# Four graph neural network layers with edge gathers and node normalization

A Trainium2 kernel in raw Bass, and a series of changes to it. Each change is traced through the code, then its result is given.

The kernel alternates node phases, which work on 7 blocks of 7 node tiles with `PE`, `V` and `A`, most of them storing tables through `SP`, with edge passes over 220 groups of four 128-edge items. In an edge pass `SP` loads indices, `G` gathers table rows into one of four slots, `V` builds selection matrices in `sel`, and `PE` multiplies them with the messages so that `V` can add the sums into `acc`. `pipeline` emits the stages of a pass with fixed lags, eight steps unrolled in front, a loop over four slots, and a tail. Explicit semaphores order the engines: in the stages of an edge pass most waits compute a count from the group number `g.n` or the slot round `g.i`, and the `g.old` guards leave out waits on groups that do not exist. `Phase.end` closes a phase with barriers around the clearing of its semaphores.

## The inputs

The reference program's inputs, by name, type and shape:

~~~text
x: float32 [6250, 128]
src: int32 [106250]
dst: int32 [106250]
edge_attr_3: float32 [106250, 3]
edge_attr_64: float32 [106250, 64]
edge_weight: float32 [106250]
L0_gnn_virt_h: float32 [1, 128]
L0_gnn_virt_edge_index: int32 [2, 1]
L0_gnn_Wq: float32 [128, 128]
L0_gnn_bq: float32 [128]
L0_gnn_Wk: float32 [128, 128]
L0_gnn_bk: float32 [128]
L0_gnn_Wv: float32 [128, 128]
L0_gnn_bv: float32 [128]
L1_gnn_W1n: float32 [128, 128]
L1_gnn_b1n: float32 [128]
L1_gnn_W2n: float32 [128, 128]
L1_gnn_b2n: float32 [128]
L1_gnn_W1e: float32 [64, 128]
L1_gnn_b1e: float32 [128]
L1_gnn_W2e: float32 [128, 128]
L1_gnn_b2e: float32 [128]
L1_gnn_gin_eps: float32 []
L1_gnn_rms_w: float32 [128]
L2_gnn_W_up0: float32 [32, 32]
L2_gnn_W_up1: float32 [32, 32]
L2_gnn_mlp_w0: float32 [8, 64]
L2_gnn_mlp_b0: float32 [64]
L2_gnn_mlp_w1: float32 [64, 64]
L2_gnn_mlp_b1: float32 [64]
L2_gnn_mlp_w2: float32 [64, 128]
L2_gnn_mlp_b2: float32 [128]
L2_gnn_W_out0: float32 [64, 32]
L2_gnn_W_out1: float32 [64, 32]
L3_gnn_W_src: float32 [128, 128]
L3_gnn_b_src: float32 [128]
L3_gnn_W_dst: float32 [128, 128]
L3_gnn_b_dst: float32 [128]
L3_gnn_W_v: float32 [128, 128]
L3_gnn_b_v: float32 [128]
~~~

## The kernel

This version passes the check below. Parts that the changes do not touch are left out, as marked.

~~~python
from contextlib import ExitStack
import concourse.bass as bass
from concourse import mybir
P = 128
N_NODES = 6250
N_EDGES = 106250
D = 128
N_TILES = -(-N_NODES // P)
N_CHUNKS = -(-N_EDGES // P)
GROUP = 4
SLOTS = 4
N_GROUPS = -(-(N_CHUNKS + N_TILES - 1) // (GROUP * SLOTS)) * SLOTS
N_ITEMS = GROUP * N_GROUPS
ITEM_TILES = -(-N_ITEMS // P)
ITEMS_PAD = ITEM_TILES * P
BLOCK = 7
N_BLOCKS = N_TILES // BLOCK
assert N_BLOCKS * BLOCK == N_TILES
FULL_TILES = N_NODES // P
REST = N_NODES - FULL_TILES * P
HEADS0, HDIM0 = 8, 16
ED = 64
MUL, NB, RH = 32, 8, 64
SQ3 = 3.0 ** 0.5
AVG = 16.0
FAR = 1 << 20
LOW = -3.0e38
LN_EPS = 1e-5
RMS_EPS = 1.1920929e-07
F32 = mybir.dt.float32
I32 = mybir.dt.int32
ALU = mybir.AluOpType
ACT = mybir.ActivationFunctionType
AX = mybir.AxisListType
DVE_ENGINE = mybir.EngineType.DVE
PE_ENGINE = mybir.EngineType.PE
SP_ENGINE = mybir.EngineType.SP
ds = bass.ds
CLIPPED = "the setup clips tiles and chunks to their tables"
# ... lines 40 to 43 left out
ACC_W = max(W0, W1, W2, W3)
class Counter:
    def __init__(self, sem, by=1):
        self.sem, self.by, self.at, self.per, self.round = sem, by, 0, 0, 0
    def did(self, instruction):
        instruction.then_inc(self.sem, self.by)
        self.at += self.by
        return self, self.at
def wait(engine, *marks):
    last = {}
    for counter, at in marks:
        last[counter] = max(at, last.get(counter, 0))
    for counter, at in last.items():
        engine.wait_ge(counter.sem, counter.round * counter.per + at)
def rounds(nc, counters, engines, n, body, ready):
    for c in counters:
        c.at = c.per = c.round = 0
# ... lines 61 to 63 left out
    with nc.Fori(1, n) as b:
        for c in counters:
            c.round, c.at = b, 0
        for e in engines:
            for c in counters:
                if c.per:
                    e.wait_ge(c.sem, b * c.per)
            e.wait_ge(ready, 1)
        body(b)
    for c in counters:
        assert c.at == c.per
class Phase(ExitStack):
    def __init__(self, nc, tag):
        super().__init__()
        self.nc, self.tag, self.sems = nc, tag, []
    def sb(self, name, shape, dt=F32):
        return self.enter_context(self.nc.sbuf_tensor(f"{self.tag}_{name}", shape, dt))
    def sem(self, name):
        self.sems.append(self.nc.alloc_semaphore(f"{self.tag}_{name}"))
        return self.sems[-1]
    def end(self):
        self.nc.all_engine_barrier()
        self.nc.clear_and_free_semaphores(self.sems)
        self.nc.all_engine_barrier()
class Group:
    def __init__(self, i, slot):
        self.i, self.slot, self.n = i, slot, i * SLOTS + slot
        self.r2 = slot % 2
        self.old = lambda k: not isinstance(self.n, int) or self.n >= k
def pipeline(nc, stages):
    depth = max(lag for lag, _ in stages)
    assert depth <= SLOTS
    def step(i, v):
        for lag, fn in stages:
            u = v - lag
            g = Group(i + u // SLOTS, u % SLOTS)
            if isinstance(g.n, int) and not 0 <= g.n < N_GROUPS:
                continue
            fn(g)
    for s in range(2 * SLOTS):
        step(s // SLOTS, s % SLOTS)
    with nc.Fori(2, N_GROUPS // SLOTS) as i:
        for v in range(SLOTS):
            step(i, v)
    for s in range(N_GROUPS, N_GROUPS + depth):
        step(s // SLOTS, s % SLOTS)
def build(nc, a):
    PE, V, A, G, SP = nc.tensor, nc.vector, nc.scalar, nc.gpsimd, nc.sync
    ENGINES = (PE, V, A, G, SP)
    root = ExitStack()
    def dram(name, shape, dt=F32):
        return nc.dram_tensor(name, shape, dt).ap()
# ... lines 116 to 120 left out
    rhat_d = dram("rhat_d", [P, ITEMS_PAD, 3])
    reset_d = dram("reset_d", [ITEMS_PAD // GROUP, GROUP * P])
    emb_d = dram("emb_d", [ITEMS_PAD // 2, NB, 2, P])
    kv_t = dram("kv_t", [N_TILES * P, 2 * D])
    x1_t = dram("x1_t", [N_TILES * P, D + 1])
    up_t = dram("up_t", [N_TILES * P, D])
    fs_t = dram("fs_t", [N_TILES * P, D])
    fsv_t = dram("fsv_t", [N_TILES * P, 2 * D])
    def by_tile(table):
        return table.rearrange("(t p) d -> p t d", p=P)
    def sb(ctx, name, shape, dt=F32):
        return ctx.enter_context(nc.sbuf_tensor(name, shape, dt))
    x = sb(root, "x", [P, N_TILES, D])
    acc = sb(root, "acc", [P, N_TILES, ACC_W])
    ident = sb(root, "ident", [P, P])
    node_iota = sb(root, "node_iota", [P, P])
    ones_row = sb(root, "ones_row", [1, P])
    tile_of = sb(root, "tile_of", [1, ITEMS_PAD], I32)
    bank = [root.enter_context(nc.psum_tensor(f"bank{i}", [P, 512], F32)) for i in range(8)]
    def counters(ctx):
        return lambda name, by=1: Counter(ctx.sem(name), by)
# ... lines 142 to 323 left out
    def node_phase(tag, body, weights=()):
        with Phase(nc, tag) as ctx:
            k = NodePhase(ctx)
            k.load(weights(ctx, k) if weights else [])
            body_fn = body(ctx, k)
            V.memset(k.small[:], 0.0).then_inc(k.ready, 1)
            V.wait_ge(k.ready, 1)
            rounds(nc, k.all, (PE, V, A), N_BLOCKS, body_fn, k.ready)
            for e in ENGINES:
                for c in k.all:
                    e.wait_ge(c.sem, c.per * N_BLOCKS)
            ctx.end()
    class NodePhase:
        def __init__(self, ctx):
            self.ctx, self.sb, self.ready = ctx, ctx.sb, ctx.sem("ready")
            make = counters(ctx)
            self.pe, self.v, self.act = make("pe"), make("v"), make("act")
            self.out = make("out", 16)
            self.w = make("w", 16)
            self.prep = make("prep")
            self.all = [self.pe, self.v, self.act, self.out]
            self.small = ctx.sb("small", [P, 4, BLOCK])
            self.square = ctx.sb("square", [P, BLOCK, D])
        def load(self, pairs):
            for to, of in pairs:
                self.w.did(SP.dma_start(to, of))
            if pairs:
                for e in ENGINES:
                    wait(e, (self.w, self.w.at))
        def prepare(self, engine, instruction):
            wait(engine, self.prep.did(instruction))
        def prepared(self):
            for e in ENGINES:
                wait(e, (self.prep, self.prep.at))
        def then(self, engine, *marks):
            wait(engine, *marks)
            engine.wait_ge(self.ready, 1)
        def transpose(self, of, to, ready, banks):
            wait(PE, *ready)
            done = []
            for n, (lo, hi) in enumerate(((0, 4), (4, BLOCK))):
                for j in range(lo, hi):
                    m = PE.transpose(bank[banks[n]][:, (j - lo) * P:(j - lo + 1) * P], of[:, j, :], ident[:])
                m = self.pe.did(m)
                wait(A, m)
                done.append(self.act.did(A.activation(
                    to[:, lo:hi, :], bank[banks[n]][:, 0:(hi - lo) * P].rearrange("p (t d) -> p t d", d=P),
                    ACT.Copy)))
            return done
        def project(self, pairs, ready, banks):
            wait(PE, *ready)
            out = []
            for n, (lo, hi) in enumerate(((0, 4), (4, BLOCK))):
                for j in range(lo, hi):
                    for k, (xt, w) in enumerate(pairs):
                        m = PE.matmul(bank[banks[n]][:, (j - lo) * P:(j - lo + 1) * P], xt[:, j, :], w,
                                      start=(k == 0), stop=(k == len(pairs) - 1))
                out.append((slice(lo, hi), bank[banks[n]][:, 0:(hi - lo) * P].rearrange("p (t d) -> p t d", d=P),
                            self.pe.did(m)))
            return out
        def moment(self, of, ready, eps, col):
            wait(A, *ready)
            m = self.act.did(A.activation(self.square[:], of, ACT.Square))
            wait(V, m)
# ... lines 388 to 395 left out
            return m
        def layernorm(self, z, to, ready):
            wait(V, *ready)
            m = self.v.did(V.tensor_reduce(self.small[:, 0, :], z, AX.X, ALU.add))
            wait(V, m)
            m = self.v.did(V.tensor_scalar(self.small[:, 0, :], self.small[:, 0, :], 1.0 / D, None, ALU.mult))
            wait(V, m)
            m = self.v.did(V.tensor_tensor(z, z, spread(self.small[:, 0, :]), ALU.subtract))
            m = self.moment(z, [m], LN_EPS, 1)
            wait(V, m)
            return self.v.did(V.tensor_tensor(to, z, spread(self.small[:, 1, :]), ALU.mult))
    def spread(col, width=D):
        return col.unsqueeze(2).to_broadcast([P, col.shape[1], width])
    def tiles_of(row):
        return row.unsqueeze(1).to_broadcast([P, BLOCK, row.shape[1]])
    def vec_row(v):
        return v.rearrange("(a n) -> a n", a=1).to_broadcast([P, v.shape[0]])
    def vec_col(v):
        return v.rearrange("(n a) -> n a", a=1)
    def project0(queries):
        def weights(ctx, k):
            k.wqkv, k.bqkv = k.sb("w3", [P, 3 * D]), k.sb("b3", [P, 3 * D])
            pairs = []
            for n, name in enumerate(("k", "v", "q")):
                pairs.append((k.wqkv[:, n * D:(n + 1) * D], a[f"L0_gnn_W{name}"]))
                pairs.append((k.bqkv[:, n * D:(n + 1) * D], vec_row(a[f"L0_gnn_b{name}"])))
            return pairs
        def make(ctx, k):
            xin, xt, kv = k.sb("xin", [P, BLOCK, D]), k.sb("xt", [P, BLOCK, D]), k.sb("kv", [P, BLOCK, 2 * D])
            def body(b):
                own = ds(b * BLOCK, BLOCK)
                m = k.act.did(A.activation(xin[:], x[:, own, :], ACT.Copy))
                ready = k.transpose(xin, xt, [m], (0, 1))
                done = project3(k, xt, ready, k.wqkv, k.bqkv, kv, queries[:, own, :])
                k.then(SP, *done)
                k.out.did(SP.dma_start(by_tile(kv_t)[:, own, :], kv[:]))
            return body
        node_phase("proj0", make, weights)
    def project3(k, xt, ready, w, bias, first, rest):
        wait(PE, *ready)
        done = []
        for j in range(BLOCK):
            b = 2 + j % 6
            if j >= 6:
                wait(PE, done[2 * (j - 6) + 1])
            m = k.pe.did(PE.matmul(bank[b][:, 0:3 * D], xt[:, j, :], w[:], start=True, stop=True))
            wait(V, m)
            done.append(k.v.did(V.tensor_tensor(first[:, j, :], bank[b][:, 0:2 * D], bias[:, 0:2 * D], ALU.add)))
            done.append(k.v.did(V.tensor_tensor(rest[:, j, :], bank[b][:, 2 * D:3 * D], bias[:, 2 * D:3 * D],
                                                ALU.add)))
        return done
    def after0(inv_root_deg):
        def make(ctx, k):
            z, t1 = k.sb("z", [P, BLOCK, D]), k.sb("t1", [P, BLOCK, D + 1])
            zs = k.sb("zs", [P, 2, BLOCK, HEADS0])
            def body(b):
# ... lines 452 to 461 left out
                for j in range(BLOCK):
                    m = k.v.did(V.tensor_tensor(
                        z[:, j, :].rearrange("p (h c) -> p h c", h=HEADS0),
                        acc[:, ds(b * BLOCK + j, 1), 0:D].rearrange("p a (h c) -> p (a h) c", h=HEADS0),
                        spread(zs[:, 1, j, :], HDIM0), ALU.mult))
                wait(V, m, mi)
                m = k.v.did(V.tensor_tensor(z[:], z[:], x[:, own, :], ALU.add))
                m = k.layernorm(z[:], x[:, own, :], [m])
                wait(V, m)
                k.v.did(V.tensor_tensor(t1[:, :, 0:D], x[:, own, :], spread(k.small[:, 2, :]), ALU.mult))
                m = k.v.did(V.tensor_copy(t1[:, :, D:D + 1], k.small[:, 2, :].unsqueeze(2)))
                k.then(SP, m)
                k.out.did(SP.dma_start(by_tile(x1_t)[:, own, :], t1[:]))
            return body
        node_phase("after0", make)
    def after1(inv_root_deg):
        def weights(ctx, k):
            k.w2e, k.w1n, k.w2n, k.up = (k.sb(n, [P, D]) for n in ("w2e", "w1n", "w2n", "up"))
            k.b2e, k.b2n, k.rms = (k.sb(n, [P, D]) for n in ("b2e", "b2n", "rms"))
            k.b1n, k.eps = k.sb("b1n", [P, 1]), k.sb("eps", [P, 1])
            k.prepare(G, G.memset(k.up[:], 0.0))
            k.prepared()
            pairs = [(k.w2e[:], a["L1_gnn_W2e"]), (k.w1n[:], a["L1_gnn_W1n"]), (k.w2n[:], a["L1_gnn_W2n"]),
                     (k.b2e[:], vec_row(a["L1_gnn_b2e"])), (k.b2n[:], vec_row(a["L1_gnn_b2n"])),
                     (k.rms[:], vec_row(a["L1_gnn_rms_w"])), (k.b1n[:], vec_col(a["L1_gnn_b1n"])),
                     (k.eps[:], a["gin_eps"].to_broadcast([P, 1])),
                     (k.up[0:MUL, 0:MUL], a["L2_gnn_W_up0"])]
            pairs += [(k.up[MUL + c:P:3, MUL + MUL * c:2 * MUL + MUL * c], a["L2_gnn_W_up1"]) for c in range(3)]
            return pairs
        def make(ctx, k):
# ... lines 492 to 495 left out
            def body(b):
# ... lines 497 to 506 left out
                for part, ps, done in k.project([(ht, k.w2e[:])], ready, (2, 3)):
                    wait(V, m, done)
                    ms = k.v.did(V.tensor_tensor(z[:, part, :], z[:, part, :], ps, ALU.add))
                wait(V, ms)
# ... lines 511 to 514 left out
                ready = k.transpose(h, ht, [m], (0, 1))
                wait(PE, *ready)
                hid = []
                for n, (lo, hi) in enumerate(((0, 4), (4, BLOCK))):
# ... lines 519 to 523 left out
                m = None
                for part, ps, done in k.project([(h, k.w2n[:])], hid, (2, 3)):
                    wait(V, done)
                    ms = k.v.did(V.tensor_tensor(z[:, part, :], ps, x1[:, part, :], ALU.add))
                wait(V, ms)
                m = k.v.did(V.tensor_tensor(z[:], z[:], tiles_of(k.b2n[:]), ALU.add))
                m = k.moment(z[:], [m], RMS_EPS, 2)
                wait(V, m)
                m = k.v.did(V.tensor_tensor(z[:], z[:], spread(k.small[:, 2, :]), ALU.mult))
                wait(V, m)
                m = k.v.did(V.tensor_tensor(z[:], z[:], tiles_of(k.rms[:]), ALU.mult))
                wait(V, m)
                m = k.v.did(V.tensor_tensor(z[:], z[:], x1[:], ALU.add))
                m = k.layernorm(z[:], h[:], [m])
                k.then(A, m)
                mx = k.act.did(A.activation(x[:, own, :], h[:], ACT.Copy))
                ready = k.transpose(h, ht, [m], (0, 1))
                out = []
                for part, ps, done in k.project([(ht, k.up[:])], ready, (2, 3)):
                    wait(V, done)
                    out.append(k.v.did(V.tensor_copy(t2[:, part, :], ps)))
                k.then(SP, *out)
                k.out.did(SP.dma_start(by_tile(up_t)[:, own, :], t2[:]))
            return body
        node_phase("after1", make, weights)
    def after2(at_dst):
        def weights(ctx, k):
            k.raw = k.sb("raw", [P, 2, MUL])
            k.wo = k.sb("wo", [P, 2, D])
            k.w3, k.b3 = k.sb("w3", [P, 3 * D]), k.sb("b3", [P, 3 * D])
            k.prepare(G, G.memset(k.wo[:], 0.0))
            k.prepare(G, G.memset(k.raw[:], 0.0))
            k.prepared()
            pairs = [(k.raw[0:2 * MUL, 0, :], a["L2_gnn_W_out0"]), (k.raw[2 * MUL:P, 0, :], a["L2_gnn_W_out1"]),
                     (k.raw[0:2 * MUL, 1, :], a["L2_gnn_W_out1"]), (k.raw[2 * MUL:P, 1, :], a["L2_gnn_W_out1"])]
            for n, name in enumerate(("src", "v", "dst")):
                pairs.append((k.w3[:, n * D:(n + 1) * D], a[f"W_{name}_t"]))
                pairs.append((k.b3[:, n * D:(n + 1) * D], vec_row(a[f"L3_gnn_b_{name}"])))
            return pairs
        def make(ctx, k):
            scale = (2 * MUL) ** -0.5 / AVG
            k.prepare(V, V.tensor_scalar(k.wo[0:2 * MUL, 0, 0:MUL], k.raw[0:2 * MUL, 0, :], scale, None, ALU.mult))
            for c, (lo, half) in enumerate(((2 * MUL, 0), (0, 1), (2 * MUL, 1))):
                for row, factor in ((lo, scale * SQ3), (lo + MUL, scale)):
                    k.prepare(V, V.tensor_scalar(k.wo[row:row + MUL, half, MUL + c:P:3],
# ... lines 569 to 572 left out
            def body(b):
                own = ds(b * BLOCK, BLOCK)
                m = k.act.did(A.activation(h[:], acc[:, own, 0:D], ACT.Copy))
                mb = k.act.did(A.activation(z[:], acc[:, own, D:2 * D], ACT.Copy))
                ready = k.transpose(h, ht, [m], (0, 1)) + k.transpose(z, ht2, [mb], (2, 3))
                for part, ps, done in k.project([(ht, k.wo[:, 0, :]), (ht2, k.wo[:, 1, :])], ready, (4, 5)):
                    wait(V, done)
                    m = k.v.did(V.tensor_tensor(z[:, part, :], ps, x[:, ds(b * BLOCK + part.start,
                                                                         part.stop - part.start), :], ALU.add))
                m = k.layernorm(z[:], h[:], [m])
                k.then(A, m)
                k.act.did(A.activation(x[:, own, :], h[:], ACT.Copy))
                ready = k.transpose(h, xt, [m], (0, 1))
                done = project3(k, xt, ready, k.w3, k.b3, t3, at_dst[:, own, 0:D])
                k.then(SP, *done)
                k.out.did(SP.dma_start(by_tile(fsv_t)[:, own, :], t3[:]))
                k.out.did(SP.dma_start(by_tile(fs_t)[:, own, :], t3[:, :, 0:D]))
            return body
        node_phase("after2", make, weights)
    def maxima(at_dst):
        def make(ctx, k):
            s, r = k.sb("s", [P, BLOCK, D]), k.sb("r", [P, BLOCK, D])
            def body(b):
                own = ds(b * BLOCK, BLOCK)
                m = k.v.did(V.tensor_tensor(s[:], acc[:, own, 0:D], at_dst[:, own, 0:D], ALU.add))
                wait(A, m)
                m = k.act.did(A.activation(r[:], s[:], ACT.Relu, scale=0.8))
                wait(V, m)
                k.v.did(V.scalar_tensor_tensor(out=at_dst[:, own, D:2 * D], in0=s[:], scalar=0.2, in1=r[:],
                                               op0=ALU.mult, op1=ALU.add))
            return body
        node_phase("maxima", make)
    def after3():
        def make(ctx, k):
            z, s, y = (k.sb(n, [P, BLOCK, D]) for n in ("z", "s", "y"))
            def body(b):
                own = ds(b * BLOCK, BLOCK)
                m = k.v.did(V.tensor_scalar(s[:], acc[:, own, D:2 * D], 1e-30, None, ALU.max))
                wait(V, m)
                m = k.v.did(V.reciprocal(z[:], s[:]))
                wait(V, m)
                m = k.v.did(V.tensor_tensor(z[:], z[:], acc[:, own, 0:D], ALU.mult))
                wait(V, m)
                m = k.v.did(V.tensor_tensor(z[:], z[:], x[:, own, :], ALU.add))
                m = k.layernorm(z[:], y[:], [m])
                k.then(A, m)
                k.act.did(A.activation(x[:, own, :], y[:], ACT.Copy))
            return body
        node_phase("after3", make)
        with nc.semaphore("written") as written:
            SP.dma_start(a["out"][0:FULL_TILES * P, :].rearrange("(t p) d -> p t d", p=P),
                         x[:, 0:FULL_TILES, :]).then_inc(written, 16)
            SP.dma_start(a["out"][FULL_TILES * P:N_NODES, :], x[0:REST, FULL_TILES, :]).then_inc(written, 16)
            SP.wait_ge(written, 32)
    class EdgePass:
        def __init__(self, ctx, table, width, sums, local, fixed=()):
            self.ctx, self.sb, self.sem, self.table, self.sums = ctx, ctx.sb, ctx.sem, table, sums
            self.src = self.sb("src", [P, N_ITEMS], I32)
            self.local = self.sb("local", [P, N_ITEMS])
            self.index = self.sb("index", [P, SLOTS, GROUP], I32)
            self.rows = self.sb("rows", [P, SLOTS, GROUP, width])
            self.sel = self.sb("sel", [P, SLOTS, GROUP, P])
            self.s_index = [self.sem(f"index{u}") for u in range(SLOTS)]
            self.s_rows = [self.sem(f"rows{u}") for u in range(SLOTS)]
            self.s_sel = self.sem("sel")
            self.s_sums = self.sem("sums")
            self.s_added = self.sem("added")
            self.s_load = self.sem("load")
            self.loads = 0
            self.zeroed = self.sem("zeroed")
            self.load([(self.src[:], src_d[:, 0:N_ITEMS]), (self.local[:], local[:, 0:N_ITEMS])] + list(fixed))
            G.memset(acc[:, :, 0:sums], 0.0).then_inc(self.zeroed, 1)
            V.wait_ge(self.zeroed, 1)
        def load(self, pairs):
            for to, of in pairs:
                SP.dma_start(to, of).then_inc(self.s_load, 16)
                self.loads += 16
            for e in ENGINES:
                e.wait_ge(self.s_load, self.loads)
        def loaded(self, engine):
            engine.wait_ge(self.s_load, self.loads)
        def gather(self, g, s_free, per=1):
            u = g.slot
            if g.old(SLOTS):
                SP.wait_ge(self.s_rows[u], g.i * 64)
                self.loaded(SP)
            SP.dma_start(self.index[:, u, :], self.src[:, ds(g.n * GROUP, GROUP)]).then_inc(self.s_index[u], 16)
            G.wait_ge(self.s_index[u], (g.i + 1) * 16)
            if g.old(SLOTS):
                G.wait_ge(s_free, (g.n - (SLOTS - 1)) * per)
            self.loaded(G)
            for i in range(GROUP):
                G.indirect_dma_start(out=self.rows[:, u, i, :], out_offset=None, in_=self.table,
                                     in_offset=bass.IndirectOffsetOnAxis(ap=self.index[:, u, i:i + 1], axis=0)
                                     ).then_inc(self.s_rows[u], 16)
        def have_rows(self, engine, g):
            engine.wait_ge(self.s_rows[g.slot], (g.i + 1) * 64)
        def select(self, g):
            if g.old(SLOTS):
                V.wait_ge(self.s_sums, (g.n - (SLOTS - 1)) * GROUP)
            for i in range(GROUP):
                m = V.tensor_scalar(self.sel[:, g.slot, i, :], node_iota[:],
                                    self.local[:, ds(g.n * GROUP + i, 1)], None, ALU.is_equal)
            m.then_inc(self.s_sel, 1)
        def scatter(self, g, parts):
            for i in range(GROUP):
                if g.old(1):
                    PE.wait_ge(self.s_added, (g.n - 1) * GROUP + i + 1)
                for at, rows in parts(i):
                    m = PE.matmul(bank[i][:, at:at + rows.shape[1]], self.sel[:, g.slot, i, :], rows,
                                  start=True, stop=True)
                m.then_inc(self.s_sums, 1)
        def add(self, g):
            tiles = self.tiles(g, DVE_ENGINE)
            for i in range(GROUP):
                V.wait_ge(self.s_sums, g.n * GROUP + i + 1)
                if i or g.old(1):
                    V.wait_ge(self.s_added, g.n * GROUP + i)
                to = acc[:, ds(tiles[i], 1), 0:self.sums]
                V.tensor_tensor(to, to, bank[i][:, 0:self.sums].unsqueeze(1), ALU.add).then_inc(self.s_added, 1)
        def tiles(self, g, engine):
            _, tiles = nc.values_load_multi_w_load_instructions(
                tile_of[0:1, ds(g.n * GROUP, GROUP)], engines=(engine,), min_val=0, max_val=N_TILES - 1,
                skip_runtime_bounds_check_because=CLIPPED)
            return tiles
        def run(self, stages):
            pipeline(nc, stages)
            for e in ENGINES:
                e.wait_ge(self.s_added, N_ITEMS)
            self.ctx.end()
    class Turned:
        def __init__(self, ps, n_bank):
            self.ps, self.bank = ps, n_bank
            self.sel_t = ps.sb("sel_t", [P, 2, GROUP, P])
            self.s_t = ps.sem("t")
            self.s_copied = ps.sem("copied")
        def turn(self, g, s_used):
            PE.wait_ge(self.ps.s_sel, g.n + 1)
            if g.old(1):
                PE.wait_ge(self.s_copied, g.n)
            for i in range(GROUP):
                m = PE.transpose(bank[self.bank][:, i * P:(i + 1) * P], self.ps.sel[:, g.slot, i, :], ident[:])
            m.then_inc(self.s_t, 1)
            A.wait_ge(self.s_t, g.n + 1)
            if g.old(2):
                A.wait_ge(s_used, g.n - 1)
            A.activation(self.sel_t[:, g.r2].rearrange("p i e -> p (i e)"), bank[self.bank][:], ACT.Copy
                         ).then_inc(self.s_copied, 1)
    def quad(b, width=P):
        return bank[b][:, 0:GROUP * width].rearrange("p (i d) -> p i d", i=GROUP)
    def edges0(queries):
        with Phase(nc, "e0") as ctx:
            ps = EdgePass(ctx, kv_t, 2 * D, W0, local_d)
            turned = Turned(ps, 4)
            B_Q, B_S = 5, 6
# ... lines 728 to 737 left out
            def gather(g):
                ps.gather(g, s_msg)
            def front(g):
                ps.select(g)
                turned.turn(g, s_q)
            def scores(g):
# ... lines 744 to 754 left out
                if g.old(1):
                    V.wait_ge(s_dots, g.n)
                V.tensor_tensor(prod[:], ps.rows[:, g.slot, :, 0:D], quad(B_Q), ALU.mult).then_inc(s_prod, 1)
                V.wait_ge(s_prod, g.n + 1)
                if g.old(1):
# ... lines 760 to 770 left out
                if g.old(2):
                    A.wait_ge(ps.s_sums, (g.n - 1) * GROUP)
                A.activation(msg[:, g.r2, :, D:D + HEADS0], clip[:].rearrange("p (i h) -> p i h", i=GROUP),
                             ACT.Exp, scale=0.25).then_inc(s_score, 1)
            def sums(g):
                PE.wait_ge(s_msg, g.n + 1)
                ps.scatter(g, lambda i: [(0, msg[:, g.r2, i, :])])
                ps.add(g)
            def message(g):
                V.wait_ge(s_score, 2 * (g.n + 1))
                for i in range(GROUP):
                    m = V.tensor_tensor(msg[:, g.r2, i, 0:D].rearrange("p (h c) -> p h c", c=HDIM0),
                                        ps.rows[:, g.slot, i, D:2 * D].rearrange("p (h c) -> p h c", c=HDIM0),
                                        spread(score[:, i * HEADS0:(i + 1) * HEADS0], HDIM0), ALU.mult)
                m.then_inc(s_msg, 1)
            ps.run([(0, gather), (0, front), (1, scores), (2, sums), (1, message)])
    def edges1():
        with Phase(nc, "e1") as ctx:
# ... lines 789 to 795 left out
            hid = ps.sb("hid", [P, 2, GROUP, D])
            s_attr = [ps.sem(f"attr{u}") for u in range(SLOTS)]
            s_h, s_relu, ones = ps.sem("h"), ps.sem("relu"), ps.sem("ones")
            B_H = (4, 5)
            V.memset(attr[ED:ED + 1, :, :, :], 1.0).then_inc(ones, 1)
            PE.wait_ge(ones, 1)
            def gather(g):
                ps.gather(g, ps.s_sums, GROUP)
                u = g.slot
                if g.old(SLOTS):
                    SP.wait_ge(s_h, g.n - (SLOTS - 1))
                ps.loaded(SP)
                _, chunks = nc.values_load_multi_w_load_instructions(
                    chunk_of[0:1, ds(g.n * GROUP, GROUP)], engines=(SP_ENGINE,), min_val=0, max_val=N_CHUNKS - 1,
                    skip_runtime_bounds_check_because=CLIPPED)
                for i in range(GROUP):
                    SP.dma_start(attr[0:ED, u, i, :], a["attr_rows"][ds(chunks[i], 1), :, :]
                                 .rearrange("a k e -> (a k) e")).then_inc(s_attr[u], 16)
            def hidden(g):
                ps.select(g)
                PE.wait_ge(s_attr[g.slot], (g.i + 1) * 64)
                if g.old(2):
                    PE.wait_ge(s_relu, (g.n - 1) * GROUP)
                for i in range(GROUP):
                    m = PE.matmul(bank[B_H[g.r2]][:, i * P:(i + 1) * P], attr[:, g.slot, i, :], w1[:],
                                  start=True, stop=True)
                m.then_inc(s_h, 1)
                A.wait_ge(s_h, g.n + 1)
                ps.have_rows(A, g)
                if g.old(2):
                    A.wait_ge(ps.s_sums, (g.n - 1) * GROUP)
                for i in range(GROUP):
                    A.activation(hid[:, g.r2, i, :], bank[B_H[g.r2]][:, i * P:(i + 1) * P], ACT.Relu,
                                 scale=ps.rows[:, g.slot, i, D:D + 1]).then_inc(s_relu, 1)
            def sums(g):
                PE.wait_ge(s_relu, (g.n + 1) * GROUP)
                PE.wait_ge(ps.s_sel, g.n + 1)
                ps.have_rows(PE, g)
                ps.scatter(g, lambda i: [(0, ps.rows[:, g.slot, i, :]), (D + 1, hid[:, g.r2, i, :])])
                ps.add(g)
            ps.run([(0, gather), (0, hidden), (1, sums)])
    def edges2():
        with Phase(nc, "e2") as ctx:
# ... lines 839 to 861 left out
            msg = ps.sb("msg", [P, 2, GROUP, W2])
            s_emb = [ps.sem(f"emb{n}") for n in range(SLOTS)]
            s_h1, s_silu1, s_h2, s_silu2, s_w, s_dir = (ps.sem(n) for n in
                                                        ("h1", "silu1", "h2", "silu2", "w", "dir"))
            s_w1ss, s_u_c, s_u, s_msg, ones = (ps.sem(n) for n in ("w1ss", "u_c", "u", "msg", "ones"))
            B_H1, B_H2, B_W, B_DIR = 4, 5, 6, 7
            V.memset(h2[RH:RH + 1, :, :], 1.0).then_inc(ones, 1)
            PE.wait_ge(ones, 1)
            def gather(g):
                ps.gather(g, s_msg)
                if g.old(SLOTS):
                    SP.wait_ge(s_h1, g.n - (SLOTS - 1))
                    ps.loaded(SP)
                SP.dma_start(emb[:, g.slot, :],
                             emb_d[ds(g.n * 2, 2), :, :, :].rearrange("a j b e -> (a j) (b e)")
                             ).then_inc(s_emb[g.slot], 16)
            def hidden1(g):
                PE.wait_ge(s_emb[g.slot], (g.i + 1) * 16)
                if g.old(1):
                    PE.wait_ge(s_silu1, g.n)
                PE.matmul(bank[B_H1][:, 0:2 * P], w0[:], emb[:, g.slot, :], start=True, stop=True
                          ).then_inc(s_h1, 1)
                A.wait_ge(s_h1, g.n + 1)
                if g.old(2):
                    A.wait_ge(s_h2, g.n - 1)
                A.activation(h1[:, g.r2, :], bank[B_H1][:, 0:2 * P], ACT.Silu, bias=b0[:]).then_inc(s_silu1, 1)
            def hidden2(g):
                PE.wait_ge(s_silu1, g.n + 1)
                if g.old(1):
                    PE.wait_ge(s_silu2, g.n)
                for h in range(2):
                    m = PE.matmul(bank[B_H2][0:RH, h * 2 * P:(h + 1) * 2 * P], w1[:, h, :], h1[:, g.r2, :], start=True, stop=True)
                m.then_inc(s_h2, 1)
                A.wait_ge(s_h2, g.n + 1)
                if g.old(2):
                    A.wait_ge(s_w, g.n - 1)
                A.activation(h2[0:RH, g.r2, :], bank[B_H2][0:RH, :], ACT.Silu, bias=b1[:]).then_inc(s_silu2, 1)
            def messages(g):
                ps.select(g)
# ... lines 901 to 914 left out
                def thrice(t):
                    return t.unsqueeze(2).to_broadcast([P, GROUP, 3, MUL])
# ... lines 917 to 923 left out
                if g.old(2):
                    V.wait_ge(ps.s_sums, (g.n - 1) * GROUP)
                V.tensor_tensor(w1ss[:], w[:, :, MUL:2 * MUL], ss, ALU.mult).then_inc(s_w1ss, 1)
                V.tensor_tensor(u_c[:], vv, direction, ALU.mult).then_inc(s_u_c, 1)
# ... lines 928 to 935 left out
            def sums(g):
                PE.wait_ge(s_msg, g.n + 1)
                PE.wait_ge(ps.s_sel, g.n + 1)
                ps.scatter(g, lambda i: [(0, msg[:, g.r2, i, :])])
                ps.add(g)
            ps.run([(0, gather), (3, sums), (0, hidden1), (1, hidden2), (2, messages)])
    def edges3_max():
        with Phase(nc, "e3m") as ctx:
            ps = EdgePass(ctx, fs_t, D, D, local_last_d)
            reset = ps.sb("reset", [P, SLOTS, GROUP * P])
            run = ps.sb("run", [P, 2, GROUP * P])
            back = ps.sb("back", [P, 2, GROUP, P])
            s_reset = [ps.sem(f"reset{u}") for u in range(SLOTS)]
            s_f, s_run, s_b, s_back, start = (ps.sem(n) for n in ("f", "run", "b", "back", "start"))
            B_F, B_B = (4, 5), (6, 7)
            V.memset(run[:], LOW).then_inc(start, 1)
            V.wait_ge(start, 1)
            def gather(g):
                ps.gather(g, s_f)
                if g.old(SLOTS):
                    SP.wait_ge(s_run, g.n - (SLOTS - 1))
                    ps.loaded(SP)
                SP.dma_start(reset[:, g.slot, :], reset_d[ds(g.n, 1), :].to_broadcast([P, GROUP * P])
                             ).then_inc(s_reset[g.slot], 16)
            def forward(g):
                ps.have_rows(PE, g)
                if g.old(2):
                    PE.wait_ge(s_run, g.n - 1)
                for i in range(GROUP):
                    m = PE.transpose(bank[B_F[g.r2]][:, i * P:(i + 1) * P], ps.rows[:, g.slot, i, :], ident[:])
                m.then_inc(s_f, 1)
                ps.select(g)
                V.wait_ge(s_f, g.n + 1)
                V.wait_ge(s_reset[g.slot], (g.i + 1) * 16)
                if g.old(1):
                    V.wait_ge(s_run, g.n)
                if g.old(2):
                    V.wait_ge(s_b, g.n - 1)
                V.tensor_tensor_scan(run[:, g.r2, :], reset[:, g.slot, :], bank[B_F[g.r2]][:],
                                     run[:, 1 - g.r2, GROUP * P - 1:GROUP * P], ALU.add, ALU.max
                                     ).then_inc(s_run, 1)
            def backward(g):
# ... lines 978 to 985 left out
                if g.old(2):
                    A.wait_ge(ps.s_sums, (g.n - 1) * GROUP)
                A.activation(back[:, g.r2].rearrange("p i d -> p (i d)"), bank[B_B[g.r2]][:], ACT.Copy
                             ).then_inc(s_back, 1)
            def sums(g):
                PE.wait_ge(s_back, g.n + 1)
                PE.wait_ge(ps.s_sel, g.n + 1)
                ps.scatter(g, lambda i: [(0, back[:, g.r2, i, :])])
                ps.add(g)
            ps.run([(0, gather), (0, forward), (1, backward), (2, sums)])
    def edges3(at_dst):
        with Phase(nc, "e3") as ctx:
            ps = EdgePass(ctx, fsv_t, 2 * D, W3, local_d)
            turned = Turned(ps, 4)
            B_A, B_M, B_E = 5, 6, 7
# ... lines 1001 to 1005 left out
            def gather(g):
                if g.old(SLOTS):
                    G.wait_ge(s_a, g.n - (SLOTS - 1))
                ps.gather(g, s_msg)
            def front(g):
                ps.select(g)
                turned.turn(g, s_a)
            def scores(g):
# ... lines 1014 to 1042 left out
                if g.old(2):
                    A.wait_ge(ps.s_sums, (g.n - 1) * GROUP)
                A.activation(msg[:, g.r2, :, D:2 * D], diff[:], ACT.Exp).then_inc(s_exp, 1)
            def sums(g):
                PE.wait_ge(s_msg, g.n + 1)
                ps.scatter(g, lambda i: [(0, msg[:, g.r2, i, :])])
                ps.add(g)
            def message(g):
                V.wait_ge(s_exp, 2 * (g.n + 1))
                V.tensor_tensor(msg[:, g.r2, :, 0:D], ps.rows[:, g.slot, :, D:2 * D], quad(B_E), ALU.mult
                                ).then_inc(s_msg, 1)
            ps.run([(0, gather), (0, front), (1, scores), (2, sums), (1, message)])
    with root:
        setup()
        with nc.sbuf_tensor("queries", [P, N_TILES, D], F32) as queries:
            project0(queries)
            edges0(queries)
        with nc.sbuf_tensor("inv_root_deg", [P, N_TILES], F32) as inv_root_deg:
# ... lines 1061 to 1064 left out
        with nc.sbuf_tensor("at_dst", [P, N_TILES, 2 * D], F32) as at_dst:
# ... lines 1066 to 1070 left out
_WEIGHTS = ["L0_gnn_Wq", "L0_gnn_bq", "L0_gnn_Wk", "L0_gnn_bk", "L0_gnn_Wv", "L0_gnn_bv",
# ... lines 1072 to 1075 left out
def kernel(**inputs):
# ... lines 1077 to 1082 left out
    def chunks(v, fill):
        v = np.concatenate([v, np.full((pad,) + v.shape[1:], fill, v.dtype)])
        return v.reshape((N_CHUNKS, P) + v.shape[1:])
# ... lines 1086 to 1101 left out
    aps = {name: nc.dram_tensor(f"in_{name}", v.shape, _mybir.dt.from_np(v.dtype), kind="ExternalInput").ap()
           for name, v in arrays.items()}
    aps["out"] = nc.dram_tensor("out_x", (N_NODES, D), F32, kind="ExternalOutput").ap()
# ... lines 1105 to 1108 left out
~~~

## The check

Each version is built for the chip and then run in the instruction-level simulator with its race detector on. The run must end, and the outputs must be finite and agree with the reference within bounds. A version can fail by a data race (a PSUM bank conflict among them), a semaphore race, a deadlock, NaN or inf, wrong values, a read of memory that it has not written, or a refusal by the build. The simulator fills memory that was never written with NaN and refuses most reads of bytes that still belong to an earlier tile.

## Change 1, to the kernel above

~~~diff
--- before.py
+++ after.py
@@ -128,6 +128,9 @@
     fsv_t = dram("fsv_t", [N_TILES * P, 2 * D])
     def by_tile(table):
         return table.rearrange("(t p) d -> p t d", p=P)
+    carrier = {e: e.alloc_register(f"carrier{n}") for n, e in enumerate((G, A))}
+    def carry(engine):
+        engine.reg_alu(carrier[engine], carrier[engine], 0, ALU.mult)
     def sb(ctx, name, shape, dt=F32):
         return ctx.enter_context(nc.sbuf_tensor(name, shape, dt))
     x = sb(root, "x", [P, N_TILES, D])
@@ -470,7 +473,7 @@
                 wait(V, m)
                 k.v.did(V.tensor_tensor(t1[:, :, 0:D], x[:, own, :], spread(k.small[:, 2, :]), ALU.mult))
                 m = k.v.did(V.tensor_copy(t1[:, :, D:D + 1], k.small[:, 2, :].unsqueeze(2)))
-                k.then(SP, m)
+                wait(SP, m)
                 k.out.did(SP.dma_start(by_tile(x1_t)[:, own, :], t1[:]))
             return body
         node_phase("after0", make)
@@ -535,14 +538,15 @@
                 wait(V, m)
                 m = k.v.did(V.tensor_tensor(z[:], z[:], x1[:], ALU.add))
                 m = k.layernorm(z[:], h[:], [m])
-                k.then(A, m)
+                wait(A, m)
+                carry(A)
                 mx = k.act.did(A.activation(x[:, own, :], h[:], ACT.Copy))
                 ready = k.transpose(h, ht, [m], (0, 1))
                 out = []
                 for part, ps, done in k.project([(ht, k.up[:])], ready, (2, 3)):
                     wait(V, done)
                     out.append(k.v.did(V.tensor_copy(t2[:, part, :], ps)))
-                k.then(SP, *out)
+                wait(SP, *out)
                 k.out.did(SP.dma_start(by_tile(up_t)[:, own, :], t2[:]))
             return body
         node_phase("after1", make, weights)
@@ -580,11 +584,12 @@
                     m = k.v.did(V.tensor_tensor(z[:, part, :], ps, x[:, ds(b * BLOCK + part.start,
                                                                          part.stop - part.start), :], ALU.add))
                 m = k.layernorm(z[:], h[:], [m])
-                k.then(A, m)
+                wait(A, m)
+                carry(A)
                 k.act.did(A.activation(x[:, own, :], h[:], ACT.Copy))
                 ready = k.transpose(h, xt, [m], (0, 1))
                 done = project3(k, xt, ready, k.w3, k.b3, t3, at_dst[:, own, 0:D])
-                k.then(SP, *done)
+                wait(SP, *done)
                 k.out.did(SP.dma_start(by_tile(fsv_t)[:, own, :], t3[:]))
                 k.out.did(SP.dma_start(by_tile(fs_t)[:, own, :], t3[:, :, 0:D]))
             return body
@@ -615,7 +620,8 @@
                 wait(V, m)
                 m = k.v.did(V.tensor_tensor(z[:], z[:], x[:, own, :], ALU.add))
                 m = k.layernorm(z[:], y[:], [m])
-                k.then(A, m)
+                wait(A, m)
+                carry(A)
                 k.act.did(A.activation(x[:, own, :], y[:], ACT.Copy))
             return body
         node_phase("after3", make)
@@ -649,18 +655,15 @@
                 self.loads += 16
             for e in ENGINES:
                 e.wait_ge(self.s_load, self.loads)
-        def loaded(self, engine):
-            engine.wait_ge(self.s_load, self.loads)
         def gather(self, g, s_free, per=1):
             u = g.slot
             if g.old(SLOTS):
                 SP.wait_ge(self.s_rows[u], g.i * 64)
-                self.loaded(SP)
             SP.dma_start(self.index[:, u, :], self.src[:, ds(g.n * GROUP, GROUP)]).then_inc(self.s_index[u], 16)
             G.wait_ge(self.s_index[u], (g.i + 1) * 16)
             if g.old(SLOTS):
                 G.wait_ge(s_free, (g.n - (SLOTS - 1)) * per)
-            self.loaded(G)
+            carry(G)
             for i in range(GROUP):
                 G.indirect_dma_start(out=self.rows[:, u, i, :], out_offset=None, in_=self.table,
                                      in_offset=bass.IndirectOffsetOnAxis(ap=self.index[:, u, i:i + 1], axis=0)
@@ -802,12 +805,11 @@
             def gather(g):
                 ps.gather(g, ps.s_sums, GROUP)
                 u = g.slot
-                if g.old(SLOTS):
-                    SP.wait_ge(s_h, g.n - (SLOTS - 1))
-                ps.loaded(SP)
                 _, chunks = nc.values_load_multi_w_load_instructions(
                     chunk_of[0:1, ds(g.n * GROUP, GROUP)], engines=(SP_ENGINE,), min_val=0, max_val=N_CHUNKS - 1,
                     skip_runtime_bounds_check_because=CLIPPED)
+                if g.old(SLOTS):
+                    SP.wait_ge(s_h, g.n - (SLOTS - 1))
                 for i in range(GROUP):
                     SP.dma_start(attr[0:ED, u, i, :], a["attr_rows"][ds(chunks[i], 1), :, :]
                                  .rearrange("a k e -> (a k) e")).then_inc(s_attr[u], 16)
@@ -871,7 +873,6 @@
                 ps.gather(g, s_msg)
                 if g.old(SLOTS):
                     SP.wait_ge(s_h1, g.n - (SLOTS - 1))
-                    ps.loaded(SP)
                 SP.dma_start(emb[:, g.slot, :],
                              emb_d[ds(g.n * 2, 2), :, :, :].rearrange("a j b e -> (a j) (b e)")
                              ).then_inc(s_emb[g.slot], 16)
@@ -954,7 +955,6 @@
                 ps.gather(g, s_f)
                 if g.old(SLOTS):
                     SP.wait_ge(s_run, g.n - (SLOTS - 1))
-                    ps.loaded(SP)
                 SP.dma_start(reset[:, g.slot, :], reset_d[ds(g.n, 1), :].to_broadcast([P, GROUP * P])
                              ).then_inc(s_reset[g.slot], 16)
             def forward(g):
~~~

The change drops repeated waits on `ready` and `s_load`, puts a `reg_alu` on a new `carrier` register after some waits on `A` and `G`, and in `edges1` loads `chunks` before the `s_h` wait. Two things are to be checked: whether every transfer or activation is still held by the waits before it, and whether `carry` may compute on `carrier` registers that nothing else sets.

`EdgePass.load` adds 16 to `self.loads` per transfer and ends with `e.wait_ge(self.s_load, self.loads)` on every engine, so each deleted `loaded` call repeats a total that `SP` and `G` have already waited for. `ready` gets its one increment from `V.memset(k.small[:], 0.0)`, and `V` executes `V.wait_ge(k.ready, 1)` before `rounds`. Every mark in the new `wait(SP, m)`, `wait(SP, *out)`, `wait(SP, *done)` and `wait(A, m)` is a later `V` instruction, so reaching it implies `ready`. In `edges1` the `attr` transfers still follow the `s_h` wait: group 4 needs 1, which group 0's last matmul adds. The indirect transfers on `G` still follow the `s_index` and `s_free` waits. All are held.

`carry` issues `engine.reg_alu(carrier[engine], carrier[engine], 0, ALU.mult)`: the register is both source and destination, and a product with 0 is 0 whatever it held. The diff introduces the name and calls `carry` with `G` and `A`, the two keys. The check names a read of memory that it has not written, and this instruction touches none; that the build also accepts a register that nothing else sets is likely, but not shown here.

Verdict: it passes the check.

Result: the version passed the check.

## Change 2, on top of change 1

~~~diff
--- before.py
+++ after.py
@@ -358,9 +358,6 @@
         def prepared(self):
             for e in ENGINES:
                 wait(e, (self.prep, self.prep.at))
-        def then(self, engine, *marks):
-            wait(engine, *marks)
-            engine.wait_ge(self.ready, 1)
         def transpose(self, of, to, ready, banks):
             wait(PE, *ready)
             done = []
@@ -430,7 +427,7 @@
                 m = k.act.did(A.activation(xin[:], x[:, own, :], ACT.Copy))
                 ready = k.transpose(xin, xt, [m], (0, 1))
                 done = project3(k, xt, ready, k.wqkv, k.bqkv, kv, queries[:, own, :])
-                k.then(SP, *done)
+                wait(SP, *done)
                 k.out.did(SP.dma_start(by_tile(kv_t)[:, own, :], kv[:]))
             return body
         node_phase("proj0", make, weights)
@@ -873,7 +870,7 @@
                 ps.gather(g, s_msg)
                 if g.old(SLOTS):
                     SP.wait_ge(s_h1, g.n - (SLOTS - 1))
-                SP.dma_start(emb[:, g.slot, :],
+                    SP.dma_start(emb[:, g.slot, :],
                              emb_d[ds(g.n * 2, 2), :, :, :].rearrange("a j b e -> (a j) (b e)")
                              ).then_inc(s_emb[g.slot], 16)
             def hidden1(g):
@@ -955,7 +952,7 @@
                 ps.gather(g, s_f)
                 if g.old(SLOTS):
                     SP.wait_ge(s_run, g.n - (SLOTS - 1))
-                SP.dma_start(reset[:, g.slot, :], reset_d[ds(g.n, 1), :].to_broadcast([P, GROUP * P])
+                    SP.dma_start(reset[:, g.slot, :], reset_d[ds(g.n, 1), :].to_broadcast([P, GROUP * P])
                              ).then_inc(s_reset[g.slot], 16)
             def forward(g):
                 ps.have_rows(PE, g)
~~~

The change removes `then`, has `project0` call `wait(SP, *done)` directly, and moves the `emb` and `reset` transfers under `if g.old(SLOTS)`. Two things are to be checked: whether the `kv_t` store starts only after every write to `kv` that `done` marks, and whether `s_emb` and `s_reset` receive, for every group from the first, the increments that `hidden1` and `forward` wait for.

`project3` returns 14 marks, two per tile for `BLOCK` = 7, all on the counter `k.v`. `wait` keeps the largest per counter, so `SP` waits for the last `V` write of the round, and `V` itself passed `V.wait_ge(k.ready, 1)` before `rounds`. The `kv_t` store is held by every write to `kv`.

`g.old(SLOTS)` is false for groups 0 to 3, whose `g.n` is a plain integer below 4. Their `emb` transfers are therefore never emitted, and the first one belongs to group 4, in slot 0. In `hidden1` for group 0, `PE` waits for `s_emb[0]` at 16. On `SP`, the transfer that would add 16 stands behind `SP.wait_ge(s_h1, g.n - (SLOTS - 1))`, which is 1 for group 4. The first increment of `s_h1` comes from group 0's matmul, which `PE` is holding. `SP` waits for `PE` and `PE` for `SP`.

The `reset` transfer has the same fault through `s_reset` and `s_run`. It would be met later, because `edges3_max` gathers `fs_t`, which `after2` stores from layer 2's sums.

Verdict: it deadlocks.

Result: the version deadlocked.

~~~text
DeadlockException: Deadlock detected!
simulate(): machine quiescent with 12 timeline(s) still parked — deadlock:
  Core 0: SP waits for PE, PE waits for SP.
  The program has branches, so an instruction said to be still to come may never run.
  Core 0: SP is stuck at I-5927 (DMACopy, kernel.py:873): e2_h1 (Sem118) is 0 and must be >= 1. PE I-5728 (Matmult, kernel.py:880) would add 1, but PE is stuck at it; 11 more instructions would add to it.
  Core 0: PE is stuck at I-5728 (Matmult, kernel.py:880): e2_emb0 (Sem114) is 0 and must be >= 16. SP I-5927 (DMACopy, kernel.py:873) would add 16, but SP is stuck at it; 1 more instruction would add to it.
[cut]
~~~

## Change 3, to the kernel above

~~~diff
--- before.py
+++ after.py
@@ -802,12 +802,11 @@
             def gather(g):
                 ps.gather(g, ps.s_sums, GROUP)
                 u = g.slot
-                if g.old(SLOTS):
-                    SP.wait_ge(s_h, g.n - (SLOTS - 1))
-                ps.loaded(SP)
                 _, chunks = nc.values_load_multi_w_load_instructions(
                     chunk_of[0:1, ds(g.n * GROUP, GROUP)], engines=(SP_ENGINE,), min_val=0, max_val=N_CHUNKS - 1,
                     skip_runtime_bounds_check_because=CLIPPED)
+                if g.old(SLOTS):
+                    SP.wait_ge(s_h, g.n - (SLOTS - 1))
                 for i in range(GROUP):
                     SP.dma_start(attr[0:ED, u, i, :], a["attr_rows"][ds(chunks[i], 1), :, :]
                                  .rearrange("a k e -> (a k) e")).then_inc(s_attr[u], 16)
~~~

In `edges1` the change moves the `s_h` wait on `SP` behind the register loads of `chunks` and drops the `loaded(SP)` call between them. Two things are to be checked: whether `chunk_of` is complete before `SP` loads registers from it, and whether no `attr` transfer into a slot starts before `s_h` shows that the slot's previous group has been read.

`load` adds 16 to `self.loads` for each transfer and, before it returns, puts `e.wait_ge(self.s_load, self.loads)` on every engine, `SP` included. The dropped `ps.loaded(SP)` asked for that same total on the same semaphore, so it could protect `chunk_of` only by a count that `SP` has already seen. The Trainium skill's DMA page states that the full increment means the data has landed. The `s_h` wait that used to precede the register loads counts matmuls reading `attr` and `w1`; about `chunk_of` it shows nothing that `SP` has not already waited for. The table is complete when `SP` reads `chunks`.

The four transfers into `attr[0:ED, u, i, :]` remain behind `SP.wait_ge(s_h, g.n - (SLOTS - 1))` in `SP`'s stream. `s_h` rises by one per group, on the last of four matmuls, and the Trainium skill's TensorE page says matmuls complete in program order. For group 4 the wait asks for 1, so group 0, the former owner of slot 0, has been read; for any later group the count covers `g.n - 4` likewise. The register loads wait for nothing from `PE`, so no circle arises.

Verdict: it passes the check.

Result: the version passed the check.

## Change 4, on top of change 1

~~~diff
--- before.py
+++ after.py
@@ -358,9 +358,6 @@
         def prepared(self):
             for e in ENGINES:
                 wait(e, (self.prep, self.prep.at))
-        def then(self, engine, *marks):
-            wait(engine, *marks)
-            engine.wait_ge(self.ready, 1)
         def transpose(self, of, to, ready, banks):
             wait(PE, *ready)
             done = []
@@ -430,7 +427,7 @@
                 m = k.act.did(A.activation(xin[:], x[:, own, :], ACT.Copy))
                 ready = k.transpose(xin, xt, [m], (0, 1))
                 done = project3(k, xt, ready, k.wqkv, k.bqkv, kv, queries[:, own, :])
-                k.then(SP, *done)
+                wait(SP, *done)
                 k.out.did(SP.dma_start(by_tile(kv_t)[:, own, :], kv[:]))
             return body
         node_phase("proj0", make, weights)
@@ -663,7 +660,6 @@
             G.wait_ge(self.s_index[u], (g.i + 1) * 16)
             if g.old(SLOTS):
                 G.wait_ge(s_free, (g.n - (SLOTS - 1)) * per)
-            carry(G)
             for i in range(GROUP):
                 G.indirect_dma_start(out=self.rows[:, u, i, :], out_offset=None, in_=self.table,
                                      in_offset=bass.IndirectOffsetOnAxis(ap=self.index[:, u, i:i + 1], axis=0)
@@ -671,10 +667,10 @@
         def have_rows(self, engine, g):
             engine.wait_ge(self.s_rows[g.slot], (g.i + 1) * 64)
         def select(self, g):
-            if g.old(SLOTS):
-                V.wait_ge(self.s_sums, (g.n - (SLOTS - 1)) * GROUP)
+            if g.old(2):
+                V.wait_ge(self.s_sums, (g.n - 1) * GROUP)
             for i in range(GROUP):
-                m = V.tensor_scalar(self.sel[:, g.slot, i, :], node_iota[:],
+                m = V.tensor_scalar(self.sel[:, g.r2, i, :], node_iota[:],
                                     self.local[:, ds(g.n * GROUP + i, 1)], None, ALU.is_equal)
             m.then_inc(self.s_sel, 1)
         def scatter(self, g, parts):
@@ -682,7 +678,7 @@
                 if g.old(1):
                     PE.wait_ge(self.s_added, (g.n - 1) * GROUP + i + 1)
                 for at, rows in parts(i):
-                    m = PE.matmul(bank[i][:, at:at + rows.shape[1]], self.sel[:, g.slot, i, :], rows,
+                    m = PE.matmul(bank[i][:, at:at + rows.shape[1]], self.sel[:, g.r2, i, :], rows,
                                   start=True, stop=True)
                 m.then_inc(self.s_sums, 1)
         def add(self, g):
@@ -702,7 +698,7 @@
             pipeline(nc, stages)
             for e in ENGINES:
                 e.wait_ge(self.s_added, N_ITEMS)
-            self.ctx.end()
+            nc.all_engine_barrier()
     class Turned:
         def __init__(self, ps, n_bank):
             self.ps, self.bank = ps, n_bank
~~~

The change replaces `then` with `wait`, drops `carry(G)`, indexes `sel` by `g.r2` in `select` and `scatter` with a higher `s_sums` threshold, and ends `run` with a barrier alone. Two things are to be checked: whether `Turned.turn` reads the part of `sel` that `select` wrote, and whether `PE` can reach the matmuls behind `select`'s `s_sums` wait without first needing that `select`.

`select` now writes `self.sel[:, g.r2, i, :]`, so only parts 0 and 1 are filled. `Turned.turn` still transposes `self.ps.sel[:, g.slot, i, :]`. For groups 0 and 1 the indices agree; for group 2 `g.r2` is 0 and `g.slot` is 2, a part that `select` never writes. That read is a fault, but it stands behind `PE.wait_ge(self.ps.s_sel, g.n + 1)`, and for group 2 this wait never ends.

In `edges0` the step of group 2 emits `front` for group 2, `scores` for group 1, then `sums` for group 0. `V` meets `V.wait_ge(self.s_sums, (g.n - 1) * GROUP)`, which asks for 4, the count reached when `scatter` of group 0 is done. On `PE` that `scatter` comes after `turn` of group 2. `turn` needs `s_sel` at 3; groups 0 and 1 have added 2, and the third increment belongs to the `select` that `V` is holding. `V` waits for matmuls behind `PE`'s wait, and `PE` waits for the `select` behind `V`'s wait, so neither moves.

Verdict: it deadlocks.

Result: the version deadlocked.

~~~text
DeadlockException: Deadlock detected!
simulate(): machine quiescent with 9 timeline(s) still parked — deadlock:
  Core 0: PE waits for DVE, DVE waits for PE.
  The program has branches, so an instruction said to be still to come may never run.
  Core 0: PE is stuck at I-992 (EventSemaphore, just before kernel.py:713): e0_sel (Sem108) is 2 and must be >= 3. DVE I-990 (TensorScalarPtr, kernel.py:673) would add 1, but comes 3 instructions after I-987, where DVE is stuck; 9 more instructions would add to it.
  Core 0: DVE is stuck at I-987 (TensorScalarPtr, kernel.py:673): e0_sums (Sem109) is 0 and must be >= 4. PE I-1054 (Matmult, kernel.py:681) would add 1, but comes 15 instructions after I-992, where PE is stuck; 47 more instructions would add to it.
[cut]
~~~
